# A change to a kernel

A Trainium2 kernel in Tile. Each change is traced through the code before it is run; then its result is given, and at the end why.

## The inputs

From the reference program:

~~~python
kernel_name = 'mk_adj_preln_d2_adj_64_eb52b3'
_drawn_inputs = setup_inputs
def setup_inputs(seed: int = 0):
    np.random.seed(seed)
    _w = jnp.asarray
    def _rec_inputs():
        import jax
        import jax.numpy as jnp
        _gk = jax.random.key(seed)
        x = -0.006082 + 1.001 * jax.random.normal(jax.random.fold_in(_gk, 1), (128, 128, 64), jnp.float32)
        _a = jax.random.bernoulli(jax.random.fold_in(_gk, 2), 0.0625, (128, 128, 128))
        _a = jnp.logical_or(_a, jnp.swapaxes(_a, -1, -2))
        _a = jnp.logical_or(_a, jnp.eye(128, dtype=bool))
        _af = _a.astype(jnp.float32)
        _af = _af * jax.random.uniform(jax.random.fold_in(_gk, 3), (128, 128, 128), jnp.float32, 0.05, 4.42607)
        adj = _af
        return x, adj
    x, adj = _rec_inputs()
    def _L0_gnn_setup():
        import jax, jax.numpy as jnp
        import numpy as np
        key = jax.random.key(seed)
        ks = jax.random.split(key, 6)
        B, N, F, H, O = (2, 512, 64, 192, 64)
        x = jax.random.normal(ks[0], (B, N, F), dtype=jnp.float32)
        adj = jax.random.normal(ks[1], (B, N, N), dtype=jnp.float32)
        W1 = jax.random.normal(ks[2], (2 * F, H), dtype=jnp.float32) * (1.0 / np.sqrt(2 * F))
        b1 = jax.random.normal(ks[3], (H,), dtype=jnp.float32) * 0.02
        W2 = jax.random.normal(ks[4], (H, O), dtype=jnp.float32) * (1.0 / np.sqrt(H))
        b2 = jax.random.normal(ks[5], (O,), dtype=jnp.float32) * 0.02
        return {'x': x, 'adj': adj, 'W1': W1, 'b1': b1, 'W2': W2, 'b2': b2}
    _L0_gnn_all = _L0_gnn_setup()
    _L0_gnn_in = {k: v for k, v in _L0_gnn_all.items() if k in ('W1', 'b1', 'W2', 'b2', )}
    del _L0_gnn_all
    def _L1_gnn_setup():
        import jax, jax.numpy as jnp
        import numpy as np
        B, N, F_IN, F_OUT = (32, 2048, 64, 64)
        key = jax.random.key(seed)
        k1, k2, k3 = jax.random.split(key, 3)
        vertices = jax.random.normal(k1, (B, N, F_IN), dtype=jnp.float32)
        g_mat = jax.random.uniform(k2, (B, N, N), dtype=jnp.float32)
        W = jax.random.normal(k3, (F_OUT, F_IN), dtype=jnp.float32) * (1.0 / np.sqrt(F_IN))
        return {'vertices': vertices, 'g_mat': g_mat, 'W': W}
    _L1_gnn_all = _L1_gnn_setup()
    _L1_gnn_in = {k: v for k, v in _L1_gnn_all.items() if k in ('W', )}
    del _L1_gnn_all
    return {
        "x": x,
        "adj": adj,
        "L0_gnn_W1": _L0_gnn_in["W1"],
        "L0_gnn_b1": _L0_gnn_in["b1"],
        "L0_gnn_W2": _L0_gnn_in["W2"],
        "L0_gnn_b2": _L0_gnn_in["b2"],
        "L1_gnn_W": _L1_gnn_in["W"],
    }
def setup_inputs(seed=0):
    import zlib
    import numpy as np
    out = dict(_drawn_inputs(seed))
    spreads = {}
    factors = {}
    for name, (base, spread) in spreads.items():
        noise = np.random.default_rng([zlib.crc32(name.encode()), seed]).standard_normal(out[name].shape)
        drawn = base * np.exp(spread * noise) if base else spread * noise
        out[name] = jnp.asarray(drawn.astype(out[name].dtype))
    for name, factor in factors.items():
        out[name] = (out[name] * factor).astype(out[name].dtype)
    return out
~~~

## The kernel

This version passes the check below. Parts that the changes do not touch are left out, as marked.

~~~python
from contextlib import ExitStack
import concourse.bass as bass
import concourse.tile as tile
from concourse import mybir
from concourse.masks import make_identity, make_upper_triangular
from concourse._compat import with_exitstack
F32 = mybir.dt.float32
F16 = mybir.dt.float16
BF16 = mybir.dt.bfloat16
I32 = mybir.dt.int32
AF = mybir.ActivationFunctionType
ALU = mybir.AluOpType
AX = mybir.AxisListType
PSUM = bass.MemoryType.PSUM
DRAM = bass.MemoryType.DRAM
P = 128
F = 64
H = 192
O = 64
EPS = 1e-5
G = 8
HG = 4
SIZES = (8, 24, 96)
ACT3 = (2,)
CAP = 8
RB = 47
BLK = ((0, 47), (47, 47), (94, 34))
SEGS = ((2, 106), (2, 72), (2, 38), (2, 20), (4, 8), (4, 2))
NT = 512
NEG = -32768.0
AT = dict(
    S2=(0.0, 1.0),
    S1B=(0.0, 1.0),
    S1A=(0.0, 1.0),
    permt=(0.25, 0.75),
    S4a=(0.3, 0.45, 0.7),
    S4b=(0.15, 0.45, 0.75),
    S4c=(0.5, 0.55, 0.65, 0.8, 0.9, 0.95),
    S0A1=(0.0, 0.4),
    S0B1=(0.4, 0.8),
    S1A1=(0.7, 0.8, 0.85, 0.9),
# ... lines 42 to 50 left out
def tile_kernel(ctx: ExitStack, tc: tile.TileContext, x, adj, W1, b1, W2, b2, W, out):
    nc = tc.nc
    B = x.shape[0]
    NGR = B // G
    NH = 2 * NGR
    sizes, left = [], B
# ... lines 57 to 61 left out
    first = [sum(sizes[:n]) // G for n in range(len(sizes))]
    batch_of = [n for n, z in enumerate(sizes) for _ in range(z // G)]
    const = ctx.enter_context(tc.tile_pool(name="const", bufs=1))
    dr = ctx.enter_context(tc.tile_pool(name="dr", bufs=2, space=DRAM))
    pctx = ctx.enter_context(ExitStack())
    pz = pctx.enter_context(tc.tile_pool(name="pz", bufs=3, space=PSUM))
    px = pctx.enter_context(tc.tile_pool(name="px", bufs=2, space=PSUM))
    def ct(shape, dt, name):
        return const.tile(shape, dt, tag=name, name=name)
    s0 = ctx.enter_context(tc.tile_pool(name="s0", bufs=2))
    prep = ctx.enter_context(tc.tile_pool(name="prep", bufs=1))
    work = ctx.enter_context(ExitStack())
    sp = work.enter_context(tc.tile_pool(name="sp", bufs=2))
    groups = [dict() for _ in range(NGR)]
    batches = [dict() for _ in sizes]
    def pt_(shape, dt, name, tag=None):
        return prep.tile(shape, dt, tag=tag or name, name=name)
    turn = [0, True]
    def misc(shape, dt, name):
        turn[0] += 1
        if turn[1] and turn[0] % 2:
            z = pz.tile([P, 2, 512], F32, tag="z", name=name)[:, 0, :]
            if dt != F32:
                z = z.bitcast(dt)
            n = 1
            for k in shape[1:]:
                n *= k
            z = z[0 : shape[0], 0:n]
            if len(shape) == 3:
                z = z.rearrange("p (a b) -> p a b", a=shape[1])
            elif len(shape) == 4:
                z = z.rearrange("p (a b c) -> p a b c", a=shape[1], b=shape[2])
            return z
        return px.tile(shape, dt, tag="px", name=name)
    ident = ct([P, P], F32, "ident")
# ... lines 97 to 101 left out
    nc.vector.memset(tri[0:64, 64:128], 0.0)
    nc.vector.scalar_tensor_tensor(tri, ident, POS0, tri, ALU.mult, ALU.add)
    half = ct([P, 2], F16, "half")
    nc.vector.memset(half, 0.0)
    nc.vector.memset(half[0:64, 0:1], 1.0)
    nc.vector.memset(half[64:128, 1:2], 1.0)
    iop = ct([P, 1], F32, "iop")
    nc.gpsimd.iota(iop, [[0, 1]], base=0, channel_multiplier=1, allow_small_or_imprecise_dtypes=True)
    ec = ct([P, 32], F16, "ec")
    nc.gpsimd.iota(ec, [[1, 32]], base=int(OV0 + POS0) + CAP + 1, channel_multiplier=0, allow_small_or_imprecise_dtypes=True)
    row16 = ct([P, P], F16, "row16")
    nc.gpsimd.iota(row16, [[1, P]], base=0, channel_multiplier=0, allow_small_or_imprecise_dtypes=True)
    big16 = ct([P, P], F16, "big16")
    nc.vector.tensor_scalar(big16, ident, 2048.0, None, ALU.mult)
    bd = ct([P, 3, G, G], F16, "bd")
    nc.gpsimd.memset(bd, 0.0)
    eps = ct([P, 1], F32, "eps")
    nc.gpsimd.memset(eps, EPS)
    seg_at, seg_e = [], []
    at = e = 0
    for c, w in SEGS:
        seg_at.append(at)
        seg_e.append(e)
        at += c * w
        e += c
    NE = e
    assert at <= NT
    NTU = at
    NM = 2 * CAP * P
    fli = ct([1, B], I32, "fli")
    tot = ct([1, 1], I32, "tot")
    flagD = tc.dram_tile([1, B], F32, name="flagD")
    def s0_load(t, i):
        d = groups[t]
        d["adj", i] = s0.tile([P, HG, P], F32, tag="adj", name=f"adj{t}_{i}", bufs=2)
        g = t * G + i * HG
        nc.sync.dma_start(d["adj", i], adj[g : g + HG].rearrange("b j k -> j b k"))
    def s0_adjt(t, i):
        d = groups[t]
        a = s0.tile([P, HG, P], F32, tag="adjT", name=f"adjT{t}_{i}", bufs=2)
        pt = misc([P, HG, P], F32, f"pt{t}_{i}")
        for q in range(HG):
            nc.tensor.transpose(pt[:, q, :], d["adj", i][:, q, :], ident)
        nc.scalar.activation(a, pt, AF.Copy)
        if i == 0:
            d["adjD"] = dr.tile([P, G, P], F32, tag="adjD", name=f"adjD{t}", bufs=NGR)
            d["WD"] = dr.tile([P, G, P], F16, tag="WD", name=f"WD{t}", bufs=NGR)
        nc.sync.dma_start(d["adjD"][:, i * HG : (i + 1) * HG, :], a)
        d["maskT", i] = s0.tile([P, HG, P], F16, tag="maskT", name=f"maskT{t}_{i}", bufs=2)
        nc.vector.tensor_scalar(d["maskT", i], a, 0.0, None, ALU.is_gt)
    def s0_w(t, i):
        d = groups[t]
        if t == 0:
            if i == 0:
                d["W"] = sp.tile([P, G, P], F16, tag="W", name=f"W{t}", bufs=2)
            w = d["W"][:, i * HG : (i + 1) * HG, :]
        else:
            w = s0.tile([P, HG, P], F16, tag="Ws", name=f"Ws{t}_{i}", bufs=2)
        pt = misc([P, HG, P], F32, f"pW{t}_{i}")
        for q in range(HG):
            nc.tensor.matmul(pt[:, q, :], d["maskT", i][:, q, :], tri, start=True, stop=True)
        nc.scalar.activation(w, pt, AF.Copy)
        if t > 0:
            nc.sync.dma_start(d["WD"][:, i * HG : (i + 1) * HG, :], w)
    def s0_x(t, i):
        n = batch_of[t]
        d, b, sb = groups[t], batches[n], sizes[n]
        k = t - first[n]
        if k == 0 and i == 0:
            b["X"] = s0.tile([P, sb, 2], F32, tag="X", name=f"X{t}", bufs=2)
        pt = misc([P, HG, 2], F32, f"pX{t}_{i}")
        for q in range(HG):
            nc.tensor.matmul(pt[:, q, :], d["maskT", i][:, q, :], half, start=True, stop=True)
        nc.vector.tensor_copy(b["X"][:, k * G + i * HG : k * G + (i + 1) * HG, :], pt)
    def s0_key(n):
        b, sb = batches[n], sizes[n]
        X = b["X"]
        T = s0.tile([P, sb, 2], F32, tag="T", name=f"T{n}", bufs=1)
        C = b["C"] = s0.tile([P, sb, 2], F32, tag="C", name=f"C{n}", bufs=1)
        nc.vector.tensor_scalar(T, X, float(CAP), float(CAP), ALU.max, ALU.subtract)
        nc.vector.tensor_scalar(C, X, float(CAP), None, ALU.min)
        b["f"] = s0.tile([P, sb], F16, tag="f", name=f"f{n}", bufs=2)
        nc.vector.tensor_scalar(b["f"], T[:, :, 0], OV0, None, ALU.add)
        o = b["o"] = s0.tile([P, sb], F32, tag="o", name=f"o{n}", bufs=1)
# ... lines 186 to 188 left out
        k1 = s0.tile([P, sb], F32, tag="k1", name=f"k1{n}", bufs=1)
        nc.vector.scalar_tensor_tensor(k1, C[:, :, 0], 16.0, C[:, :, 1], ALU.mult, ALU.add)
        nc.vector.scalar_tensor_tensor(k1, o, 256.0, k1, ALU.mult, ALU.add)
        key = s0.tile([P, sb], F32, tag="key", name=f"key{n}", bufs=1)
        nc.vector.tensor_scalar(key, k1, 128.0, iop, ALU.mult, ALU.add)
        pk = misc([sb, P], F32, f"pk{n}")
        nc.tensor.transpose(pk, key, ident)
        b["ks"] = s0.tile([sb, P], F32, tag="ks", name=f"ks{n}", bufs=1)
        nc.vector.tensor_copy(b["ks"], pk)
        b["st"] = s0.tile([sb, P], F32, tag="st", name=f"st{n}", bufs=1)
    def s0_sort(n, i):
        b = batches[n]
        s = b["st"][:, 8 * i : 8 * i + 8]
        nc.vector.max(out=s, in_=b["ks"])
        if i < P // 8 - 1:
            nc.vector.match_replace(
                out=b["ks"], in_to_replace=s, in_values=b["ks"], imm_value=-1.0
            )
    def s0_dec(n):
        b, sb = batches[n], sizes[n]
        ki = s0.tile([sb, P], I32, tag="ki", name=f"ki{n}", bufs=1)
        nc.vector.tensor_copy(ki, b["st"])
        di = s0.tile([sb, 4, P], I32, tag="di", name=f"di{n}", bufs=1)
# ... lines 212 to 217 left out
        df = s0.tile([sb, 4, P], F16, tag="df", name=f"df{n}", bufs=1)
        nc.vector.tensor_copy(df, di)
        b["df"] = df
        b["jD"] = dr.tile([sb, P], F16, tag="jD", name=f"jD{n}", bufs=2)
        nc.sync.dma_start(b["jD"], df[:, 0, :])
    def s0_ind(n, i):
        b, sb = batches[n], sizes[n]
        df = b["df"]
        if i == 0:
            b["ind"] = s0.tile([sb, NM + NT], F16, tag="ind", name=f"ind{n}", bufs=1)
            if NTU < NT:
                nc.vector.memset(b["ind"][:, NM + NTU :], 0.0)
        m = b["ind"][:, 0:NM].rearrange("p (e a r) -> p e a r", a=2, e=CAP)
        u = b["ind"][:, NM:]
        if i < CAP // 2:
            for e in (2 * i, 2 * i + 1):
                nc.vector.tensor_scalar(m[:, e, :, :], df[:, 1:3, :], float(e), None, ALU.is_le)
        else:
            i -= CAP // 2
            (c, w), a, e = SEGS[i], seg_at[i], seg_e[i]
            for k in range(c):
                nc.vector.tensor_scalar(
                    u[:, a + k * w : a + (k + 1) * w],
                    df[:, 3, 0:w],
                    float(e + k),
                    None,
                    ALU.is_le,
                )
    def s0_end(n):
        b, sb = batches[n], sizes[n]
        df = b["df"]
        if n > 0:
            b["iD"] = dr.tile([sb, NM + NT], F16, tag="iD", name=f"iD{n}", bufs=2)
            nc.sync.dma_start(b["iD"], b["ind"])
        else:
            for hf in range(2):
                r0 = 96 + hf * HG
                nc.sync.dma_start(MA[hf][2][r0 : r0 + HG, :], b["ind"][hf * HG : (hf + 1) * HG, :])
        dg = s0.tile([sb, P], BF16, tag="dg", name=f"dg{n}", bufs=1)
        nc.vector.tensor_tensor(dg, df[:, 1, :], df[:, 2, :], ALU.add)
        nc.vector.tensor_tensor(dg, dg, df[:, 3, :], ALU.add)
        b["gD"] = dr.tile([sb, P], BF16, tag="gD", name=f"gD{n}", bufs=2)
        nc.sync.dma_start(b["gD"], dg)
        over = s0.tile([sb, P], F16, tag="over", name=f"over{n}", bufs=1)
        nc.vector.tensor_tensor(over, df[:, 3, :], room[0:sb, :], ALU.subtract)
        fl = s0.tile([sb, 1], F32, tag="fl", name=f"fl{n}", bufs=1)
        nc.vector.tensor_reduce(fl, over, AX.X, ALU.max)
        g0 = first[n] * G
        nc.sync.dma_start(flagD[:, g0 : g0 + sb].rearrange("o g -> g o"), fl)
        if n == len(sizes) - 1:
            flf = s0.tile([1, B], F32, tag="flf", name="flf", bufs=1)
# ... lines 269 to 271 left out
    def s1_perm(t):
        d, b = groups[t], batches[batch_of[t]]
        i = t - first[batch_of[t]]
        jb = sp.tile([P, G, P], F16, tag="ov", name=f"jb{t}", bufs=1)
        nc.sync.dma_start(
            jb.rearrange("p g r -> p (g r)"),
            b["jD"][i * G : (i + 1) * G, :]
            .rearrange("g r -> (g r)")
            .unsqueeze(0)
            .to_broadcast([P, G * P]),
        )
        d["W"] = sp.tile([P, G, P], F16, tag="W", name=f"W{t}", bufs=2)
        nc.sync.dma_start(d["W"], d["WD"])
        d["perm"] = sp.tile([P, G, P], F16, tag="perm", name=f"perm{t}", bufs=2)
        nc.vector.tensor_scalar(d["perm"], jb, iop, None, ALU.is_equal)
    def s1_permt(t, i):
        d = groups[t]
        if i == 0:
            d["permT"] = sp.tile([P, G, P], BF16, tag="permT", name=f"permT{t}", bufs=2)
        pt = misc([P, HG, P], F16, f"pp{t}_{i}")
        for q in range(HG):
            nc.tensor.transpose(pt[:, q, :], d["perm"][:, i * HG + q, :], ident16)
        nc.scalar.activation(d["permT"][:, i * HG : (i + 1) * HG, :], pt, AF.Copy)
    def norm(src, name, n=G):
        shape = [P, n, F]
        def small(tag):
            return sp.tile([P, G], F32, tag=tag, name=f"{tag}{name}")[:, 0:n]
        def wide(tag):
            return sp.tile([P, G, F], F32, tag=tag, name=f"{tag}{name}", bufs=1)[:, 0:n, :]
        sm, mean = small("sm"), small("mean")
        nc.vector.tensor_reduce(sm, src, AX.X, ALU.add)
        nc.vector.tensor_scalar(mean, sm, 1.0 / F, None, ALU.mult)
        xc = wide("xc")
        nc.gpsimd.tensor_tensor(xc, src, mean.unsqueeze(2).to_broadcast(shape), ALU.subtract)
        sq = wide("sq")
        nc.scalar.activation(sq, xc, AF.Square)
        vs, sd, rs = small("vs"), small("sd"), small("rs")
        nc.vector.tensor_reduce(vs, sq, AX.X, ALU.add)
        nc.scalar.activation(sd, vs, AF.Sqrt, bias=eps, scale=1.0 / F)
        nc.vector.reciprocal(rs, sd)
        nc.gpsimd.tensor_tensor(xc, xc, rs.unsqueeze(2).to_broadcast(shape), ALU.mult)
        return xc
    def s1_load(t):
        d = groups[t]
        d["x"] = sp.tile([P, G, F], F32, tag="x", name=f"x{t}", bufs=1)
        nc.sync.dma_start(d["x"], x[t * G : (t + 1) * G].rearrange("b n f -> n b f"))
    def s1_norm(t):
        d = groups[t]
        xn = norm(d["x"], f"a{t}")
        d["hp"] = sp.tile([P, G, 2, F], F16, tag="hp", name=f"hp{t}", bufs=1)
        nc.scalar.activation(d["hp"][:, :, 0, :], xn, AF.Relu)
        nc.vector.scalar_tensor_tensor(
            d["hp"][:, :, 1, :], xn, 0.0, d["hp"][:, :, 0, :], ALU.max, ALU.subtract
        )
    def s1_ht(t, hf, q):
        d = groups[t]
        if q == 0:
            d["hT", hf] = sp.tile([P, HG, 2, P], F16, tag="hT", name=f"hT{t}_{hf}", bufs=2)
        pt = misc([P, 2, 2, P], F32, f"ph{t}_{hf}_{q}")
        for i in range(2):
            g = hf * HG + 2 * q + i
            l = d["hp"][:, g, :, :].rearrange("p a f -> p (a f)")
            nc.tensor.matmul(pt[:, i, 0, :], l, ident16, start=True, stop=True)
            nc.tensor.matmul(pt[:, i, 1, :], l, d["perm"][:, g, :], start=True, stop=True)
        nc.scalar.activation(d["hT", hf][:, 2 * q : 2 * q + 2, :, :], pt, AF.Copy)
    def s1_ac(t, hf, q):
        d = groups[t]
        if q == 0:
            d["pt", hf] = sp.tile([P, 2, 2, HG, H], F16, tag="pt", name=f"pt{t}_{hf}", bufs=3)
        o = d["pt", hf][:, :, :, q, :]
        pp = misc([P, 2, H], F32, f"pac{t}_{hf}_{q}")
        for i, w in ((0, wC), (1, wA)):
            for p in range(2):
                nc.tensor.matmul(
                    pp[:, i, :], d["hT", hf][:, q, i, :], w[:, p, :], start=p == 0, stop=p == 1
                )
        nc.scalar.activation(o[:, 0], pp, AF.Copy)
        nc.vector.tensor_tensor(o[:, 1], pp, o[:, 0], ALU.subtract)
    def s1_stack(t, hf):
        d, b = groups[t], batches[batch_of[t]]
        hh = 2 * t + hf
        src = d["pt", hf]
        cs = d["CS", hf] = sp.tile([P, 2, HG, H], F16, tag="CS", name=f"CS{t}_{hf}", bufs=3)
        for p in range(2):
            for kb in range(2):
                nc.sync.dma_start(
                    cs[p * 64 : (p + 1) * 64, kb, :, :], src[kb * 64 : (kb + 1) * 64, p, 0, :, :]
                )
            for i, (r0, n) in enumerate(BLK):
                nc.sync.dma_start(
                    AS[hh % 3][p * RB : p * RB + n, i, :, :], src[r0 : r0 + n, p, 1, :, :]
                )
    def s1_silence(t, hf):
        b = batches[batch_of[t]]
        hh = 2 * t + hf
        g0 = (t - first[batch_of[t]]) * G + hf * HG
        r0 = 96 + (hh % 3) * HG
        if t == 0:
            return
        nc.sync.dma_start(MA[hh % 2][2][r0 : r0 + HG, :], b["iD"][g0 : g0 + HG, :])
    def s2_wt(t):
        d, b = groups[t], batches[batch_of[t]]
        i = t - first[batch_of[t]]
        ov = sp.tile([P, G, P], F16, tag="ov", name=f"ov{t}", bufs=1)
        thr = POS0 + CAP + 1
        nc.vector.tensor_scalar(ov[:, :, 0:64], d["W"][:, :, 0:64], thr, OV0, ALU.is_ge, ALU.mult)
        nc.vector.scalar_tensor_tensor(
# ... lines 379 to 385 left out
        d["WT"] = sp.tile([P, G, P], F16, tag="WT", name=f"WT{t}", bufs=2)
        nc.vector.tensor_tensor(d["WT"], ov, d["W"], ALU.add)
    def s2_pos(t, hf, q):
        d = groups[t]
        if q == 0:
            d["pn", hf] = sp.tile([P, 2, HG, P], F16, tag="pn", name=f"pn{t}_{hf}", bufs=1)
        pt = misc([P, 2, 2, P], F32, f"pm{t}_{hf}_{q}")
        for i in range(2):
            g = hf * HG + 2 * q + i
            nc.tensor.matmul(pt[:, 0, i, :], d["W"][:, g, :], d["perm"][:, g, :], start=True, stop=True)
            nc.tensor.matmul(pt[:, 1, i, :], d["WT"][:, g, :], d["perm"][:, g, :], start=True, stop=True)
        nc.scalar.activation(d["pn", hf][:, :, 2 * q : 2 * q + 2, :], pt, AF.Copy)
        if q == 1:
            d["pm", hf] = sp.tile([P, 2, HG, P], F16, tag="pm", name=f"pm{t}_{hf}", bufs=2)
            for kb in range(2):
                for p in range(2):
                    nc.sync.dma_start(
                        d["pm", hf][p * 64 : (p + 1) * 64, kb, :, :],
                        d["pn", hf][kb * 64 : (kb + 1) * 64, 0, :, :],
                    )
    def s2_main(t, hf, b):
        d = groups[t]
        o = sp.tile([P, 2, 2, HG, P], F16, tag="OH", name=f"OH{t}_{hf}_{b}", bufs=8)
        d["OH", hf, b] = o
        for i in range(2):
            nc.vector.tensor_scalar(
                o[:, i], d["pm", hf], POS0 + 2 * b + i + 1, None, ALU.is_equal
            )
    def s2_tail(t, hf):
        d = groups[t]
        o = sp.tile([P, HG, NT], F16, tag="OH", name=f"OH{t}_{hf}_4", bufs=8)
# ... lines 417 to 439 left out
        m, u, _ = MA[(2 * t + hf) % 2]
# ... lines 441 to 480 left out
    def emit(ops_list):
        n = max(len(o) for o in ops_list)
        for i in range(n):
            for ops in ops_list:
                if i < len(ops):
                    o, l, r, st = ops[i]
                    nc.tensor.matmul(o, l, r, start=st, stop=i == len(ops) - 1)
    def bank(unit, b):
        t, hf, u = unit["id"]
        z = pz.tile([P, 2, 512], F32, tag="z", name=f"z{t}_{hf}_{u}_{b}")
# ... lines 491 to 501 left out
        if b < 2 or (b == 2 and u in ACT3):
            acc = sp.tile(
# ... lines 504 to 524 left out
    def fold(unit):
        t, hf, u = unit["id"]
        d = groups[t]
        if "F0" not in d:
            d["F0"] = sp.tile([P, G, P], F32, tag="F0", name=f"F0_{t}", bufs=1)
            d["F1"] = sp.tile([P, G // 2, P], F32, tag="F1", name=f"F1_{t}", bufs=1)
# ... lines 531 to 541 left out
    def s4_load(t, g0, n):
        d, b = groups[t], batches[batch_of[t]]
        i = (t - first[batch_of[t]]) * G + g0
        d["D"] = sp.tile([3, G, P], BF16, tag="D", name=f"D{t}_{g0}", bufs=1)
# ... lines 546 to 549 left out
        d["x1"] = sp.tile([P, G, F], F32, tag="x1", name=f"x1{t}_{g0}", bufs=2)
        i = t * G + g0
        nc.sync.dma_start(d["x1"][:, 0:n, :], x[i : i + n].rearrange("b n f -> n b f"))
        d["adjL"] = sp.tile([P, G, P], F32, tag="adjL", name=f"adjL{t}_{g0}", bufs=1)
        nc.sync.dma_start(d["adjL"][:, 0:n, :], d["adjD"][:, g0 : g0 + n, :])
    def s4_y(t, g0, n):
        d = groups[t]
        py = misc([P, n, O], F32, f"py{t}_{g0}")
        for g in range(n):
            o = py[:, g, :]
            if g % 2 == 0:
                q = (g0 + g) // 2
                nc.tensor.matmul(py[:, g : g + 2, :].rearrange("p g o -> p (g o)"), d["F1"][:, q, :], w2b, start=g == 0, stop=False)
            nc.tensor.matmul(o, d["F0"][:, g0 + g, :], w2a, start=False, stop=False)
            nc.tensor.matmul(o, d["D"][:, g, :], b2p[0:3, :], start=False, stop=g == n - 1)
        y = sp.tile([P, 3, 512], BF16, tag="y3", name=f"y3{t}_{g0}", bufs=1)
        r = sp.tile([P, 512], F32, tag="sq", name=f"yres{t}_{g0}", bufs=1)
        pf = py.rearrange("p g o -> p (g o)")
        c = slice(0, n * O)
        nc.scalar.activation(y[:, 0, c], pf, AF.Copy)
        nc.vector.tensor_tensor(r[:, c], pf, y[:, 0, c], ALU.subtract)
        nc.scalar.activation(y[:, 1, c], r[:, c], AF.Copy)
        nc.gpsimd.tensor_tensor(y[:, 2, c], r[:, c], y[:, 1, c], ALU.subtract)
        d["y3"] = y
    def s4_x1(t, g0, n):
        d = groups[t]
        pu = misc([P, n, F], F32, f"pu{t}_{g0}")
        for g in range(n):
            for p in range(3):
                nc.tensor.matmul(
                    pu[:, g, :],
                    d["permT"][:, g0 + g, :],
                    d["y3"][:, p, g * 64 : (g + 1) * 64],
                    start=p == 0,
                    stop=p == 2,
                )
        d["x1"] = d["x1"][:, 0:n, :]
        nc.vector.tensor_tensor(d["x1"], pu, d["x1"], ALU.add)
    def s4_norm(t, g0, n):
        d = groups[t]
        xn = norm(d["x1"], f"b{t}_{g0}", n)
        nc.scalar.activation(xn, xn, AF.Relu)
        d["h2"] = xn
    def s4_agg(t, g0, n):
        d = groups[t]
        pg = misc([P, n // 2, P], F32, f"pg{t}_{g0}")
        for g in range(n):
            s = slice((g % 2) * F, (g % 2 + 1) * F)
            nc.tensor.matmul(
                pg[s, g // 2, :], d["h2"][:, g, :], d["adjL"][:, g, :], start=True, stop=True
            )
        d["ag"] = sp.tile([P, G // 2, P], F32, tag="yT", name=f"ag{t}_{g0}", bufs=1)
        nc.scalar.activation(d["ag"][:, 0 : n // 2, :], pg, AF.Copy)
    def s4_out(t, g0, n):
        d = groups[t]
        po = misc([P, n // 2, P], F32, f"po{t}_{g0}")
        for q in range(n // 2):
            nc.tensor.matmul(po[:, q, :], d["ag"][:, q, :], wlt, start=True, stop=True)
        ot = d["x1"].rearrange("p g f -> p (g f)")
        nc.vector.tensor_tensor(ot, po.rearrange("p q r -> p (q r)"), ot, ALU.add)
        i = t * G + g0
        nc.sync.dma_start(out[i : i + n].rearrange("b n o -> n b o"), d["x1"])
    def r0_key(i):
        b = batches[0]
        d = groups[0]
        if i == 0:
            d["perm"] = sp.tile([P, G, P], F16, tag="perm", name="perm0", bufs=2)
        ac = s0.tile([P, 2, HG], F16, tag="kac", name=f"kac{i}", bufs=2)
        hs = slice(i * HG, (i + 1) * HG)
        C, o = b["C"], b["o"]
        nc.vector.scalar_tensor_tensor(ac[:, 0, :], o[:, hs], 16.0, C[:, hs, 0], ALU.mult, ALU.add)
        nc.vector.tensor_scalar(ac[:, 1, :], C[:, hs, 1], 128.0, iop, ALU.mult, ALU.add)
        key = s0.tile([P, HG], F32, tag="key0", name=f"key0{i}", bufs=2)
        nc.vector.scalar_tensor_tensor(key, ac[:, 0, :], 2048.0, ac[:, 1, :], ALU.mult, ALU.add)
        pk = misc([P, HG, P], F32, f"pkb{i}")
        for q in range(HG):
            for p, m in ((0, big16), (1, ident16)):
                nc.tensor.matmul(
                    pk[:, q, :],
                    ac[:, p, q : q + 1].to_broadcast([P, P]),
                    m,
                    start=q == 0 and p == 0,
                    stop=q == HG - 1 and p == 1,
                )
        cmp = s0.tile([P, HG, P], F16, tag="Ws", name=f"cmp{i}", bufs=2)
        nc.vector.tensor_tensor(cmp, pk, key.unsqueeze(2).to_broadcast([P, HG, P]), ALU.is_gt)
        rank = s0.tile([P, HG], F32, tag="rank", name=f"rank{i}", bufs=2)
        nc.vector.tensor_reduce(rank, cmp, AX.X, ALU.add)
        for q in range(HG):
            nc.vector.tensor_scalar(
                d["perm"][:, i * HG + q, :], row16, rank[:, q : q + 1], None, ALU.is_equal
            )
    def r0_counts():
        b, d = batches[0], groups[0]
        C, o = b["C"], b["o"]
        v = bd.rearrange("p q g m -> p q (g m)")
        n = G * G
        for q in range(2):
            nc.vector.tensor_copy(v[:, q, 0 : n : G + 1], C[:, :, q])
        nc.vector.tensor_copy(v[:, 2, 0 : n : G + 1], o)
        pd = misc([G, 3, P], F32, "pdf")
        for q in range(3):
            for g in range(G):
                nc.tensor.matmul(
                    pd[:, q, :],
                    bd[:, q, g, :],
                    d["perm"][:, g, :],
                    start=q == 0 and g == 0,
                    stop=q == 2 and g == G - 1,
                )
        df = s0.tile([G, 4, P], F16, tag="df", name="df0", bufs=1)
        nc.vector.tensor_copy(df[:, 1:4, :], pd)
        b["df"] = df
    def S0A(t):
        L = []
        for i in range(2):
            L.append(lambda i=i: s0_load(t, i))
            L.append(lambda i=i: s0_adjt(t, i))
            L.append(lambda i=i: s0_w(t, i))
            L.append(lambda i=i: s0_x(t, i))
        return L
    def S0B(n):
        L = []
        if n > 0:
            L = [lambda: s0_key(n)]
            for i in range(P // 8):
                L.append(lambda i=i: s0_sort(n, i))
            L.append(lambda: s0_dec(n))
        for i in range(CAP // 2 + len(SEGS)):
            L.append(lambda i=i: s0_ind(n, i))
        L.append(lambda: s0_end(n))
        return L
    def S1A(t):
        return [
            lambda: s1_load(t),
            lambda: s1_perm(t),
            lambda: s1_norm(t),
            lambda: s2_wt(t),
        ]
    def S1B(t, hf):
        L = []
        for q in range(HG // 2):
            L.append(lambda q=q: s1_ht(t, hf, q))
        for q in range(HG):
            L.append(lambda q=q: s1_ac(t, hf, q))
        L.append(lambda: s1_stack(t, hf))
        return L
    def S2(t, hf):
        L = [lambda: s1_silence(t, hf)]
        for q in range(HG // 2):
            L.append(lambda q=q: s2_pos(t, hf, q))
        for b in range(4):
            L.append(lambda b=b: s2_main(t, hf, b))
        L.append(lambda: s2_tail(t, hf))
        return L
    def S4(t, g0=0, n=G):
        fs = (s4_load, s4_y, s4_x1, s4_norm, s4_agg, s4_out)
        return [lambda f=f: f(t, g0, n) for f in fs]
    def run(L):
        for f in L:
            f()
    for i in range(2):
        s0_load(0, i)
    s1_load(0)
    AS = [ct([P, 3, HG, H], F16, f"AS{i}") for i in range(3)]
    for t in AS:
        nc.gpsimd.memset(t[0:64], 0.0)
    def quiet_rows(i):
        nc.scalar.activation(
            AS[i][96:128],
            ident[96:128, 96 + i * HG : 96 + (i + 1) * HG]
            .unsqueeze(1)
            .unsqueeze(3)
            .to_broadcast([32, 3, HG, H]),
            AF.Copy,
            scale=NEG,
        )
    quiet_rows(0)
    wa = pt_([P, H], F32, "wa")
    wb = pt_([P, H], F32, "wb")
    w1 = pt_([P, H], F32, "w1")
    b1b = pt_([P, H], F32, "b1b")
    nc.sync.dma_start(w1, W1)
    nc.sync.dma_start(b1b, b1.unsqueeze(0).to_broadcast([P, H]))
    for i in range(2):
        s = slice(i * F, (i + 1) * F)
        nc.sync.dma_start(wb[s, :], W1[F : 2 * F, :])
        nc.sync.dma_start(wa[s, :], W1[0:F, :])
    for i in range(2):
        s0_adjt(0, i)
        s0_x(0, i)
        s0_w(0, i)
    s0_key(0)
    for i in range(2):
        r0_key(i)
    s1_norm(0)
    s2_wt(0)
    eights = pt_([P, 1], F32, "eights")
    nc.vector.memset(eights, 8.0)
    aw = pt_([P, H], F32, "aw")
    nc.vector.scalar_tensor_tensor(aw, w1, -1.0, w1, ALU.mult, ALU.max)
    pb = misc([P, H], F32, "pb")
    nc.tensor.matmul(pb, eights.to_broadcast([P, P]), aw, start=True, stop=True)
    nc.vector.scalar_tensor_tensor(aw, b1b, -1.0, b1b, ALU.mult, ALU.max)
    nc.vector.tensor_tensor(aw, pb, aw, ALU.add)
    nc.vector.tensor_scalar(aw, aw, 2.0**-100, None, ALU.max)
    ex = aw.bitcast(I32)
    nc.vector.tensor_scalar(ex, ex, 0x7F800000, None, ALU.bitwise_and)
    sc = pt_([P, H], F32, "sc")
    nc.vector.tensor_scalar(sc.bitcast(I32), ex, -1.0, float(267 << 23), ALU.mult, ALU.add)
    def split2(hi, lo, src):
        nc.vector.tensor_copy(hi, src)
        nc.vector.tensor_tensor(lo, src, hi, ALU.subtract)
    wA = ct([P, 2, H], F16, "wA")
    wC = ct([P, 2, H], F16, "wC")
    nc.vector.tensor_tensor(wa, wa, wb, ALU.add)
    nc.vector.tensor_tensor(wa, wa, sc, ALU.mult)
    split2(wA[:, 0, :], wA[:, 1, :], wa)
    nc.vector.scalar_tensor_tensor(wb, wb, -1.0, sc, ALU.mult, ALU.mult)
    split2(wC[:, 0, :], wC[:, 1, :], wb)
    nc.vector.tensor_tensor(b1b, b1b, sc, ALU.mult)
    bh = pt_([P, 2, H], F16, "bh")
    split2(bh[:, 0, :], bh[:, 1, :], b1b)
    bpat = pt_([P, H], F16, "bpat")
    nc.vector.tensor_scalar(bpat, bh[:, 0, :], ident[:, 2 * RB : 2 * RB + 1], None, ALU.mult)
    nc.vector.scalar_tensor_tensor(
        bpat, bh[:, 1, :], ident[:, 2 * RB + 1 : 2 * RB + 2], bpat, ALU.mult, ALU.add
    )
    def bias_rows(t):
        nc.vector.tensor_copy(
            t[64:96], bpat[64:96, :].unsqueeze(1).unsqueeze(1).to_broadcast([32, 3, HG, H])
        )
    bias_rows(AS[0])
    pat = pt_([P, P], F16, "pat")
    ones2 = pt_([P, 1], F32, "ones2")
    nc.vector.tensor_tensor(
        ones2, ident[:, 2 * RB : 2 * RB + 1], ident[:, 2 * RB + 1 : 2 * RB + 2], ALU.add
    )
    for c0, n in BLK:
        nc.vector.tensor_tensor(pat[:, c0 : c0 + n], ident[:, 0:n], ident[:, RB : RB + n], ALU.add)
    nc.vector.tensor_scalar(pat, pat, ones2, None, ALU.add)
    MA = []
    for i in range(2):
        t = ct([P, NM + NT], F16, f"MA{i}")
        nc.vector.tensor_copy(
            t[:, 0:NM].rearrange("p (a r) -> p a r", r=P),
            pat.unsqueeze(1).to_broadcast([P, 2 * CAP, P]),
        )
        u = t[:, NM:]
        for (c, w), a in zip(SEGS, seg_at):
            nc.vector.tensor_copy(
                u[:, a : a + c * w].rearrange("p (c w) -> p c w", c=c),
                pat[:, 0:w].unsqueeze(1).to_broadcast([P, c, w]),
            )
        MA.append((t[:, 0:NM].rearrange("p (a r) -> p a r", r=P), u, t))
    for q in range(HG // 2):
        s2_pos(0, 0, q)
    r0_counts()
    run(S1B(0, 0))
    room = ct([P, P], F16, "room")
    nc.vector.memset(room, 0.0)
    for c, w in SEGS:
        nc.vector.tensor_scalar(room[:, 0:w], room[:, 0:w], float(c), None, ALU.add)
    run(S0B(0))
    run(S2(0, 0)[1 + HG // 2 :])
    for i in (1, 2):
        quiet_rows(i)
        bias_rows(AS[i])
    run(S1B(0, 1))
    b2b = pt_([P, O], F32, "b2b")
    w2a = ct([P, O], F32, "w2a")
    w2b = ct([P, P], F32, "w2b")
    wl = pt_([P, P], F32, "wl", "wb")
    wlt = ct([P, P], F32, "wlt")
    nc.vector.memset(w2b, 0.0)
    nc.vector.memset(wl, 0.0)
    nc.sync.dma_start(b2b, b2.unsqueeze(0).to_broadcast([P, O]))
    nc.sync.dma_start(w2a, W2[0:P, :])
    for i in range(2):
        s = slice(i * F, (i + 1) * F)
        nc.sync.dma_start(w2b[s, s], W2[P:H, :])
        nc.sync.dma_start(wl[s, s], W)
    si = pt_([P, P + P], F32, "si", "w1")
    nc.vector.tensor_scalar(si.bitcast(I32)[:, 0:H], ex, 1.0, float(13 << 23), ALU.mult, ALU.subtract)
    nc.vector.tensor_copy(si[:, H:], si[:, P:H])
# ... lines 835 to 858 left out
    plan = [[] for _ in range(NH)]
    def put(hh, L, at):
        plan[hh] += list(zip(at, L))
    def even(n, a=0.0, b=1.0):
        return [a + (b - a) * (i + 0.5) / n for i in range(n)]
    for hh in range(NH):
        t, hf = divmod(hh, 2)
        if hh + 1 < NH:
            L = S2((hh + 1) // 2, (hh + 1) % 2)
            put(hh, L, even(len(L), *AT["S2"]))
        if hh + 2 < NH and hh > 0:
            L = S1B((hh + 2) // 2, (hh + 2) % 2)
            put(hh, L, even(len(L), *AT["S1B"]))
        if hf == 1 and t + 2 < NGR:
            L = S1A(t + 2)
            put(hh, L, even(len(L), *AT["S1A" if t + 2 != first[-1] else "S1A2"]))
        if hf == 0:
            put(hh, [lambda t=t, i=i: s1_permt(t, i) for i in range(2)], AT["permt"])
        if t > 0:
            L = S4(t - 1)
            if hf == 0:
                put(hh, L[:3], AT["S4a"])
            else:
                put(hh, L[3:], AT["S4b"])
        if hh == NH - 1:
            put(hh, S4(t, 0, HG), AT["S4c"])
    if len(sizes) > 1:
        L = [f for t in range(first[1], first[1] + sizes[1] // G) for f in S0A(t)]
        put(0, L, even(len(L), *AT["S0A1"]))
        L = S0B(1)
        put(0, L, even(len(L), *AT["S0B1"]))
        put(0, S1A(1), AT["S1A1"])
        L = S1B(1, 0)
        put(0, L, even(len(L), *AT["S1B1"]))
    if len(sizes) > 2:
        L = [f for t in range(first[2], NGR) for f in S0A(t)]
        h1 = AT["h1"]
        for i in range(h1):
            k0, k1 = (j * len(L) // h1 for j in (i, i + 1))
            M = L[k0:k1]
            put(1 + i, M, even(len(M), *AT["S0A2"]))
        L = S0B(2)
        put(h1 + 1, L, even(len(L), *AT["S0B2"]))
    prev = None
    for t in range(NGR):
        for hf in range(2):
            merged = sorted(plan[2 * t + hf], key=lambda a: a[0])
            steps = []
            for u in range(3):
# ... lines 908 to 926 left out
    fb = ctx.enter_context(tc.tile_pool(name="fb", bufs=1))
    pf = ctx.enter_context(tc.tile_pool(name="pf", bufs=1, space=PSUM))
    pj = ctx.enter_context(tc.tile_pool(name="pj", bufs=2, space=PSUM))
    def ft(shape, name, dt=F32, bufs=1):
        return fb.tile(shape, dt, tag=name, name=f"fb_{name}", bufs=bufs)
    def dense_norm(src, h):
        sm = ft([P, 1], "sm")
        nc.vector.tensor_reduce(sm, src, AX.X, ALU.add)
# ... lines 935 to 937 left out
        sq = ft([P, F], "sq")
# ... lines 939 to 942 left out
        nc.scalar.activation(sd, vs, AF.Sqrt, bias=eps, scale=1.0 / F)
# ... lines 944 to 946 left out
    def dense(g):
# ... lines 948 to 966 left out
        pa = pf.tile([P, P], F32, tag="pa", name="fb_pa")
# ... lines 968 to 970 left out
        pa = pf.tile([P, P], F32, tag="pa", name="fb_pa2")
# ... lines 972 to 976 left out
        pb = pf.tile([P, 2, H], F32, tag="pb", name="fb_pb")
        nc.tensor.matmul(pb[:, 0, :], hT, wsum, start=True, stop=True)
        nc.tensor.matmul(pb[:, 1, :], hT, wlow, start=True, stop=True)
        A = ft([P, H], "A")
        nc.vector.tensor_tensor(A, pb[:, 0, :], bias1, ALU.add)
        C = ft([P, H], "C")
        nc.vector.tensor_copy(C, pb[:, 1, :])
        hm0 = pf.tile([P, P], F32, tag="hm0", name="fb_hm0")
        hm1 = pf.tile([F, P], F32, tag="hm1", name="fb_hm1")
        for j in range(P):
            z = pj.tile([P, H], F32, tag="z", name=f"fb_z{j}")
# ... lines 988 to 997 left out
        py = pf.tile([P, P], F32, tag="pa", name="fb_py")
# ... lines 999 to 1005 left out
        pg = pf.tile([P, P], F32, tag="pa", name="fb_pg")
# ... lines 1007 to 1009 left out
        po = pf.tile([P, P], F32, tag="pa", name="fb_po")
# ... lines 1011 to 1020 left out
_INS = ["x", "adj", "L0_gnn_W1", "L0_gnn_b1", "L0_gnn_W2", "L0_gnn_b2", "L1_gnn_W"]
_OUTS = [((128, 128, 64), "float32")]
def kernel(**inputs):
# ... lines 1024 to 1030 left out
    for name in _INS:
        a = _np.ascontiguousarray(inputs[name])
        arrays[f"in_{name}_dram"] = a
        args.append(nc.dram_tensor(f"in_{name}_dram", a.shape, _mybir.dt.from_np(a.dtype), kind="ExternalInput").ap())
    for i, (shape, dtype) in enumerate(_OUTS):
        dt = _mybir.dt.from_np(_np.dtype(dtype))
        args.append(nc.dram_tensor(f"out_{i}_dram", shape, dt, kind="ExternalOutput").ap())
# ... lines 1038 to 1043 left out
~~~

## The check

Each version is built for the chip and then run in the instruction-level simulator with its race detector on. The run must end, and the outputs must be finite and agree with the reference within bounds. A version can fail by a data race, a semaphore race, a deadlock, NaN or inf, wrong values, a read of memory that it has not written, or a refusal by the build. The simulator fills memory that was never written with NaN and refuses most reads of bytes that still belong to an earlier tile. Tile gives a tile its slot at its first write; tiles of one tag take their slots in the order in which the code first writes them, while other ready work may be reordered; a deadlock over slots is found when the kernel is built.

## Change 1, to the kernel above

~~~diff
--- before.py
+++ after.py
@@ -31,8 +31,8 @@
 AT = dict(
     S2=(0.0, 1.0),
     S1B=(0.0, 1.0),
-    S1A=(0.0, 1.0),
-    permt=(0.25, 0.75),
+    S1A=(0.2, 1.0),
+    permt=(0.05, 0.15),
     S4a=(0.3, 0.45, 0.7),
     S4b=(0.15, 0.45, 0.75),
     S4c=(0.5, 0.55, 0.65, 0.8, 0.9, 0.95),
@@ -113,6 +113,8 @@
     nc.gpsimd.iota(row16, [[1, P]], base=0, channel_multiplier=0, allow_small_or_imprecise_dtypes=True)
     big16 = ct([P, P], F16, "big16")
     nc.vector.tensor_scalar(big16, ident, 2048.0, None, ALU.mult)
+    one16 = ct([P, 1], F16, "one16")
+    nc.vector.memset(one16, 1.0)
     bd = ct([P, 3, G, G], F16, "bd")
     nc.gpsimd.memset(bd, 0.0)
     eps = ct([P, 1], F32, "eps")
@@ -235,6 +237,14 @@
         else:
             i -= CAP // 2
             (c, w), a, e = SEGS[i], seg_at[i], seg_e[i]
+            if c * w < 40:
+                nc.vector.tensor_tensor(
+                    u[:, a : a + c * w].rearrange("g (c w) -> g c w", c=c),
+                    df[:, 3, 0:w].unsqueeze(1).to_broadcast([sb, c, w]),
+                    row16[0:sb, e : e + c].unsqueeze(2).to_broadcast([sb, c, w]),
+                    ALU.is_le,
+                )
+                return
             for k in range(c):
                 nc.vector.tensor_scalar(
                     u[:, a + k * w : a + (k + 1) * w],
@@ -287,7 +297,7 @@
     def s1_permt(t, i):
         d = groups[t]
         if i == 0:
-            d["permT"] = sp.tile([P, G, P], BF16, tag="permT", name=f"permT{t}", bufs=2)
+            d["permT"] = sp.tile([P, G, P], F32, tag="permT", name=f"permT{t}", bufs=1)
         pt = misc([P, HG, P], F16, f"pp{t}_{i}")
         for q in range(HG):
             nc.tensor.transpose(pt[:, q, :], d["perm"][:, i * HG + q, :], ident16)
@@ -319,10 +329,9 @@
         d = groups[t]
         xn = norm(d["x"], f"a{t}")
         d["hp"] = sp.tile([P, G, 2, F], F16, tag="hp", name=f"hp{t}", bufs=1)
-        nc.scalar.activation(d["hp"][:, :, 0, :], xn, AF.Relu)
-        nc.vector.scalar_tensor_tensor(
-            d["hp"][:, :, 1, :], xn, 0.0, d["hp"][:, :, 0, :], ALU.max, ALU.subtract
-        )
+        nc.scalar.activation(xn, xn, AF.Relu)
+        nc.scalar.activation(d["hp"][:, :, 0, :], xn, AF.Copy)
+        nc.gpsimd.tensor_tensor(d["hp"][:, :, 1, :], xn, d["hp"][:, :, 0, :], ALU.subtract)
     def s1_ht(t, hf, q):
         d = groups[t]
         if q == 0:
@@ -358,7 +367,7 @@
                     cs[p * 64 : (p + 1) * 64, kb, :, :], src[kb * 64 : (kb + 1) * 64, p, 0, :, :]
                 )
             for i, (r0, n) in enumerate(BLK):
-                nc.sync.dma_start(
+                (nc.gpsimd if hh == 0 else nc.sync).dma_start(
                     AS[hh % 3][p * RB : p * RB + n, i, :, :], src[r0 : r0 + n, p, 1, :, :]
                 )
     def s1_silence(t, hf):
@@ -562,27 +571,15 @@
                 nc.tensor.matmul(py[:, g : g + 2, :].rearrange("p g o -> p (g o)"), d["F1"][:, q, :], w2b, start=g == 0, stop=False)
             nc.tensor.matmul(o, d["F0"][:, g0 + g, :], w2a, start=False, stop=False)
             nc.tensor.matmul(o, d["D"][:, g, :], b2p[0:3, :], start=False, stop=g == n - 1)
-        y = sp.tile([P, 3, 512], BF16, tag="y3", name=f"y3{t}_{g0}", bufs=1)
-        r = sp.tile([P, 512], F32, tag="sq", name=f"yres{t}_{g0}", bufs=1)
-        pf = py.rearrange("p g o -> p (g o)")
-        c = slice(0, n * O)
-        nc.scalar.activation(y[:, 0, c], pf, AF.Copy)
-        nc.vector.tensor_tensor(r[:, c], pf, y[:, 0, c], ALU.subtract)
-        nc.scalar.activation(y[:, 1, c], r[:, c], AF.Copy)
-        nc.gpsimd.tensor_tensor(y[:, 2, c], r[:, c], y[:, 1, c], ALU.subtract)
-        d["y3"] = y
+        d["y"] = sp.tile([P, G, O], F32, tag="y", name=f"y{t}_{g0}", bufs=1)
+        nc.scalar.activation(d["y"][:, 0:n, :], py, AF.Copy)
     def s4_x1(t, g0, n):
         d = groups[t]
         pu = misc([P, n, F], F32, f"pu{t}_{g0}")
         for g in range(n):
-            for p in range(3):
-                nc.tensor.matmul(
-                    pu[:, g, :],
-                    d["permT"][:, g0 + g, :],
-                    d["y3"][:, p, g * 64 : (g + 1) * 64],
-                    start=p == 0,
-                    stop=p == 2,
-                )
+            nc.tensor.matmul(
+                pu[:, g, :], d["permT"][:, g0 + g, :], d["y"][:, g, :], start=g == 0, stop=g == n - 1
+            )
         d["x1"] = d["x1"][:, 0:n, :]
         nc.vector.tensor_tensor(d["x1"], pu, d["x1"], ALU.add)
     def s4_norm(t, g0, n):
@@ -632,9 +629,12 @@
                     stop=q == HG - 1 and p == 1,
                 )
         cmp = s0.tile([P, HG, P], F16, tag="Ws", name=f"cmp{i}", bufs=2)
-        nc.vector.tensor_tensor(cmp, pk, key.unsqueeze(2).to_broadcast([P, HG, P]), ALU.is_gt)
+        nc.vector.tensor_tensor(cmp, pk, key.unsqueeze(2).to_broadcast([P, HG, P]), ALU.is_lt)
+        pr = misc([P, HG], F32, f"prk{i}")
+        for q in range(HG):
+            nc.tensor.matmul(pr[:, q : q + 1], cmp[:, q, :], one16, start=q == 0, stop=q == HG - 1)
         rank = s0.tile([P, HG], F32, tag="rank", name=f"rank{i}", bufs=2)
-        nc.vector.tensor_reduce(rank, cmp, AX.X, ALU.add)
+        nc.vector.tensor_copy(rank, pr)
         for q in range(HG):
             nc.vector.tensor_scalar(
                 d["perm"][:, i * HG + q, :], row16, rank[:, q : q + 1], None, ALU.is_equal
@@ -658,15 +658,20 @@
                     stop=q == 2 and g == G - 1,
                 )
         df = s0.tile([G, 4, P], F16, tag="df", name="df0", bufs=1)
-        nc.vector.tensor_copy(df[:, 1:4, :], pd)
+        nc.scalar.activation(df[:, 1:4, :], pd, AF.Copy)
         b["df"] = df
-    def S0A(t):
-        L = []
-        for i in range(2):
-            L.append(lambda i=i: s0_load(t, i))
-            L.append(lambda i=i: s0_adjt(t, i))
-            L.append(lambda i=i: s0_w(t, i))
-            L.append(lambda i=i: s0_x(t, i))
+    def S0A(ts):
+        U = [(t, i) for t in ts for i in range(2)]
+        L = [lambda u=u: s0_load(*u) for u in U[:2]]
+        for k, u in enumerate(U):
+            L.append(lambda u=u: s0_adjt(*u))
+            if k + 2 < len(U):
+                L.append(lambda u=U[k + 2]: s0_load(*u))
+            if k > 0:
+                L.append(lambda u=U[k - 1]: s0_w(*u))
+                L.append(lambda u=U[k - 1]: s0_x(*u))
+        L.append(lambda: s0_w(*U[-1]))
+        L.append(lambda: s0_x(*U[-1]))
         return L
     def S0B(n):
         L = []
@@ -711,20 +716,20 @@
     for i in range(2):
         s0_load(0, i)
     s1_load(0)
+    warm = pt_([P, 1], F32, "warm")
+    nc.scalar.activation(warm, eps, AF.Sqrt)
     AS = [ct([P, 3, HG, H], F16, f"AS{i}") for i in range(3)]
-    for t in AS:
-        nc.gpsimd.memset(t[0:64], 0.0)
-    def quiet_rows(i):
-        nc.scalar.activation(
-            AS[i][96:128],
-            ident[96:128, 96 + i * HG : 96 + (i + 1) * HG]
-            .unsqueeze(1)
-            .unsqueeze(3)
-            .to_broadcast([32, 3, HG, H]),
-            AF.Copy,
-            scale=NEG,
-        )
-    quiet_rows(0)
+    nc.gpsimd.memset(AS[0][0:96], 0.0)
+    nc.scalar.activation(
+        AS[0][96:128],
+        ident[96:128, 96 : 96 + HG].unsqueeze(1).unsqueeze(3).to_broadcast([32, 3, HG, H]),
+        AF.Copy,
+        scale=NEG,
+    )
+    nc.gpsimd.memset(AS[1], 0.0)
+    nc.sync.dma_start(AS[2], AS[1])
+    for i in (1, 2):
+        nc.sync.dma_start(AS[i][96 + i * HG : 96 + (i + 1) * HG], AS[0][96 : 96 + HG])
     wa = pt_([P, H], F32, "wa")
     wb = pt_([P, H], F32, "wb")
     w1 = pt_([P, H], F32, "w1")
@@ -747,27 +752,28 @@
     eights = pt_([P, 1], F32, "eights")
     nc.vector.memset(eights, 8.0)
     aw = pt_([P, H], F32, "aw")
-    nc.vector.scalar_tensor_tensor(aw, w1, -1.0, w1, ALU.mult, ALU.max)
+    nc.scalar.activation(aw, w1, AF.Abs)
+    ab = pt_([P, H], F32, "sc")
+    nc.scalar.activation(ab, b1b, AF.Abs)
     pb = misc([P, H], F32, "pb")
     nc.tensor.matmul(pb, eights.to_broadcast([P, P]), aw, start=True, stop=True)
-    nc.vector.scalar_tensor_tensor(aw, b1b, -1.0, b1b, ALU.mult, ALU.max)
-    nc.vector.tensor_tensor(aw, pb, aw, ALU.add)
+    nc.vector.tensor_tensor(aw, pb, ab, ALU.add)
     nc.vector.tensor_scalar(aw, aw, 2.0**-100, None, ALU.max)
     ex = aw.bitcast(I32)
     nc.vector.tensor_scalar(ex, ex, 0x7F800000, None, ALU.bitwise_and)
     sc = pt_([P, H], F32, "sc")
     nc.vector.tensor_scalar(sc.bitcast(I32), ex, -1.0, float(267 << 23), ALU.mult, ALU.add)
     def split2(hi, lo, src):
-        nc.vector.tensor_copy(hi, src)
-        nc.vector.tensor_tensor(lo, src, hi, ALU.subtract)
+        nc.scalar.activation(hi, src, AF.Copy)
+        nc.gpsimd.tensor_tensor(lo, src, hi, ALU.subtract)
     wA = ct([P, 2, H], F16, "wA")
     wC = ct([P, 2, H], F16, "wC")
-    nc.vector.tensor_tensor(wa, wa, wb, ALU.add)
+    nc.gpsimd.tensor_tensor(wa, wa, wb, ALU.add)
     nc.vector.tensor_tensor(wa, wa, sc, ALU.mult)
     split2(wA[:, 0, :], wA[:, 1, :], wa)
     nc.vector.scalar_tensor_tensor(wb, wb, -1.0, sc, ALU.mult, ALU.mult)
     split2(wC[:, 0, :], wC[:, 1, :], wb)
-    nc.vector.tensor_tensor(b1b, b1b, sc, ALU.mult)
+    nc.gpsimd.tensor_tensor(b1b, b1b, sc, ALU.mult)
     bh = pt_([P, 2, H], F16, "bh")
     split2(bh[:, 0, :], bh[:, 1, :], b1b)
     bpat = pt_([P, H], F16, "bpat")
@@ -775,11 +781,11 @@
     nc.vector.scalar_tensor_tensor(
         bpat, bh[:, 1, :], ident[:, 2 * RB + 1 : 2 * RB + 2], bpat, ALU.mult, ALU.add
     )
-    def bias_rows(t):
-        nc.vector.tensor_copy(
-            t[64:96], bpat[64:96, :].unsqueeze(1).unsqueeze(1).to_broadcast([32, 3, HG, H])
+    for t in AS:
+        nc.sync.dma_start(
+            t[2 * RB : 2 * RB + 2].rearrange("p b g h -> p (b g) h"),
+            bpat[2 * RB : 2 * RB + 2, :].unsqueeze(1).to_broadcast([2, 3 * HG, H]),
         )
-    bias_rows(AS[0])
     pat = pt_([P, P], F16, "pat")
     ones2 = pt_([P, 1], F32, "ones2")
     nc.vector.tensor_tensor(
@@ -791,30 +797,27 @@
     MA = []
     for i in range(2):
         t = ct([P, NM + NT], F16, f"MA{i}")
+        MA.append((t[:, 0:NM].rearrange("p (a r) -> p a r", r=P), t[:, NM:], t))
+    m, u, t = MA[0]
+    nc.vector.tensor_copy(m, pat.unsqueeze(1).to_broadcast([P, 2 * CAP, P]))
+    for (c, w), a in zip(SEGS, seg_at):
         nc.vector.tensor_copy(
-            t[:, 0:NM].rearrange("p (a r) -> p a r", r=P),
-            pat.unsqueeze(1).to_broadcast([P, 2 * CAP, P]),
+            u[:, a : a + c * w].rearrange("p (c w) -> p c w", c=c),
+            pat[:, 0:w].unsqueeze(1).to_broadcast([P, c, w]),
         )
-        u = t[:, NM:]
-        for (c, w), a in zip(SEGS, seg_at):
-            nc.vector.tensor_copy(
-                u[:, a : a + c * w].rearrange("p (c w) -> p c w", c=c),
-                pat[:, 0:w].unsqueeze(1).to_broadcast([P, c, w]),
-            )
-        MA.append((t[:, 0:NM].rearrange("p (a r) -> p a r", r=P), u, t))
+    nc.sync.dma_start(MA[1][2][:, 0 : NM + NTU], t[:, 0 : NM + NTU])
     for q in range(HG // 2):
         s2_pos(0, 0, q)
     r0_counts()
     run(S1B(0, 0))
+    if len(sizes) > 1:
+        run(S0A(range(first[1], first[1] + sizes[1] // G)))
     room = ct([P, P], F16, "room")
     nc.vector.memset(room, 0.0)
     for c, w in SEGS:
         nc.vector.tensor_scalar(room[:, 0:w], room[:, 0:w], float(c), None, ALU.add)
     run(S0B(0))
     run(S2(0, 0)[1 + HG // 2 :])
-    for i in (1, 2):
-        quiet_rows(i)
-        bias_rows(AS[i])
     run(S1B(0, 1))
     b2b = pt_([P, O], F32, "b2b")
     w2a = ct([P, O], F32, "w2a")
@@ -872,7 +875,7 @@
         if hf == 1 and t + 2 < NGR:
             L = S1A(t + 2)
             put(hh, L, even(len(L), *AT["S1A" if t + 2 != first[-1] else "S1A2"]))
-        if hf == 0:
+        if hf == 1:
             put(hh, [lambda t=t, i=i: s1_permt(t, i) for i in range(2)], AT["permt"])
         if t > 0:
             L = S4(t - 1)
@@ -883,15 +886,13 @@
         if hh == NH - 1:
             put(hh, S4(t, 0, HG), AT["S4c"])
     if len(sizes) > 1:
-        L = [f for t in range(first[1], first[1] + sizes[1] // G) for f in S0A(t)]
-        put(0, L, even(len(L), *AT["S0A1"]))
         L = S0B(1)
         put(0, L, even(len(L), *AT["S0B1"]))
         put(0, S1A(1), AT["S1A1"])
         L = S1B(1, 0)
         put(0, L, even(len(L), *AT["S1B1"]))
     if len(sizes) > 2:
-        L = [f for t in range(first[2], NGR) for f in S0A(t)]
+        L = S0A(range(first[2], NGR))
         h1 = AT["h1"]
         for i in range(h1):
             k0, k1 = (j * len(L) // h1 for j in (i, i + 1))
~~~

### Trace

1. Hunks in order.
- `AT`: `S1A` starts at 0.2; `permt` at 0.05, 0.15.
- `one16`: new const [128,1] F16.
- `s0_ind`: segments with `c*w < 40` use one broadcast `tensor_tensor`.
- `s1_permt`: tag `permT` becomes F32, bufs=1.
- `s1_norm`: in-place Relu, ScalarE copy, GpSimd subtract.
- `s1_stack`: `AS` DMAs for `hh == 0` issue from GpSimd.
- `s4_y`, `s4_x1`: tag `y` F32 replaces `y3`/`yres`; one fp32 matmul per graph, one group.
- `r0_key`: `is_lt`, rank by matmul into `pr`.
- `r0_counts`: the copy moves to ScalarE.
- `S0A`: pipelined over (t, i); tags `adj`, `adjT`, `maskT`, `Ws`, `X`.
- `warm`; `AS` built by memset and DMA.
- `aw`, `ab` (tag `sc`), `split2`, and two products change engines.
- Bias rows by DMA; `MA[1]` copied from `MA[0]`.
- `S0A` of batch 1 runs in the prologue; `permt` moves to `hf == 1`.

2. `s0_ind`. The products `c*w` are 212, 144, 76, 40, 32, 8, so only (4,8) and (4,2) take the new path. `seg_e` is 0, 2, 4, 6, 8, 12. `row16[0:sb, 8:12]` holds 8..11 and `row16[0:sb, 12:16]` holds 12..15, equal to `e + k`. Both inputs start at partition 0. The values are unchanged.

3. One slot of `permT`: can it deadlock or lose its writer? `s1_permt(t)` sits in hh=2t+1 at 0.05 and 0.15. The reader `s4_x1(t)` is `L[2]` of `S4(t)` in hh=2t+2 at 0.7. The next write is in hh=2t+3.
- t=0: write hh=1, read hh=2, next write hh=3.
- t=7: write hh=15, read hh=16.
- t=15: write hh=31 at 0.05/0.15; `S4(15,0,HG)` reads at 0.65; the last read of `permT14` was in hh=30.
The second half of t=15 lies in left-out lines 908 to 926. Each write follows the previous tile's reader in program order, so the single slot is free.

4. The later read of `perm` (bufs=2). `perm{t}` is now read in hh=2t+1 up to 0.15. `perm{t+2}` takes the same slot and is written by `s1_perm`, item 1 of 4 in `S1A(t+2)`, at 0.2+0.8·1.5/4 = 0.5. The read at 0.15 precedes it. For t+2 = `first[-1]` = 4 the times come from `AT["S1A2"]`, which is left out (lines 42 to 50). For hh=5 (t=2) a write before 0.15 would need the slot that `perm2` still holds; the printed lines do not show such a value.

5. `s4_x1` accumulation. `pu` is [128,8,64] fp32 = 2048 B, one bank. `start=g == 0` clears the bits of the whole bank on all four quadrants. The Trainium skill, "PSUM — Partial Sum Buffer", states that a later matmul without the first flag overwrites where the bit is clear. Columns g·64..g·64+63 are disjoint, so g=1..7 overwrite. Both operands are F32; the permutation holds 0 and 1 exactly. `y[:, 0:n]` is written for the same n that is read. Space per partition: `permT` 2×2048 becomes 1×4096; `y3` 3072 becomes `y` 2048. No growth.

6. `r0_key`. `pk[p,q,j]` = 2048·ac0[j] + ac1[j] = key[j]. `cmp[p,q,j]` = key[j] < key[p]. The matmul contracts over p: `pr[j,q]` = count of p with key[p] > key[j]. The old rank of node p was the count of j with key[j] > key[p]. These are the same function. `pr` columns 0..3 are disjoint in one bank, started once. `one16` is written by the memset before use; both operands are F16.

7. `s1_norm`: hi = f16(relu(xn)), lo = relu(xn) − hi, as before. GpSimd reads only SBUF here and in `split2`, `wa`, `b1b`. The one PSUM operand, `pb`, stays on VectorE. The GpSimd writes of `wide("xc")` and `hp` are tile accesses that Tile tracks.

8. `S0A` slots, U = (1,0),(1,1),(2,0),(2,1),(3,0),(3,1). Order: load U0, load U1, adjt U0, load U2, adjt U1, load U3, w U0, x U0, adjt U2, and so on. `adj` has two slots: load U2 follows adjt U0, the last reader of its slot. `maskT` has two slots: adjt U2 follows w U0 and x U0. At k=5 adjt U5 follows w/x U3, then w/x U4, then the tail w/x U5. `d["WD"]` is created in adjt (t,0) before w (t,0). `X` has two slots: `X0` and `X1`. `Ws` tiles `cmp0`, `cmp1` are consumed in `r0_key` before. `adjD`, `WD` are DRAM tiles with bufs=NGR. No cycle arises.

9. `AS` contents.
- `AS[0]`: rows 0..95 zero, rows 96..127 from `ident`: row 96+g is NEG at graph g, rows 100..127 zero.
- `AS[1]`: zero; rows 100..103 receive `AS[0][96:100]`. Old: row 100+g NEG at g. Equal.
- `AS[2]`: copied from `AS[1]` while still zero in program order; rows 104..107 receive the same rows. The copy's read and the later write into `AS[1]` are a tracked write-after-read.
- Bias: old rows 64..95 took `bpat`, which is zero except rows 94 and 95. New: rows 94, 95 by DMA, [2,12,192] on both sides, the rest zero. The Trainium skill, "DMA: Bandwidth & Descriptors", allows a source to repeat; the zero step stays inside the partition.
`s1_stack` writes rows up to 47+47 = 94, exclusive, so the bias rows survive. The GpSimd DMAs are F16 to F16 copies.

10. Tag `sc` with one slot. `ab` is written by `activation(ab, b1b, AF.Abs)` and read last by `tensor_tensor(aw, pb, ab, ALU.add)`. `sc` is first written three lines later from `ex`, which depends on that add. The slot, [128,192] F32 in both cases, is released in time. `aw` is read by the matmul before the add overwrites it. Abs equals max(−x, x); the Trainium skill, "ScalarE: Activation LUTs", lists abs in every table set with a 1 ULP budget, and only the exponent bits of the sum are kept.

11. `MA[1]`. NTU = 212+144+76+40+32+8 = 512 = NT, so the DMA covers all 2048+512 = 2560 columns, and the copies wrote all of them. Does `MA[1]` inherit indicator rows of `MA[0]`? The copy is traced before `run(S0B(0))`, where `s0_end` writes rows 96..99 of `MA[0]` and 100..103 of `MA[1]`. It reads only the pattern, and the later write waits on it.

12. `r0_counts`: ScalarE reads PSUM fp32 [8,3,128] from partition 0 and writes F16 small integers, exact. `warm` reads `eps`, written by the earlier memset, and nothing reads it.

13. Weighing. No certain fault is found. The open items are the left-out `S1A2` times, the left-out step merging, and the builder's acceptance of `AF.Abs` and the mixed-dtype GpSimd subtracts. The riskiest new access is the single `permT` slot with the delayed `perm` read; it is closed by `if hf == 1:` with `permt=(0.05, 0.15)` ahead of `s1_perm` at 0.5 and behind `s4_x1` of the previous half-step. The version is expected to pass.

Verdict before the run: it passes the check (chance of passing: 77 in 100).

### Result

The version passed the check.

## Why change 1 passed

A near version read memory that it had not written, or went out of bounds:

~~~text
RuntimeError: Attempt to read data for sbuf tensor AS0_120 (id: 23) accessed memory that's partially uninitialized
~~~

From that version to this one:

~~~diff
--- before.py
+++ after.py
@@ -720,5 +720,5 @@
     nc.scalar.activation(warm, eps, AF.Sqrt)
     AS = [ct([P, 3, HG, H], F16, f"AS{i}") for i in range(3)]
-    nc.gpsimd.memset(AS[0][0:64], 0.0)
+    nc.gpsimd.memset(AS[0][0:96], 0.0)
     nc.scalar.activation(
         AS[0][96:128],
~~~

The weak place is the fill of `AS[0]`. The old kernel zeroed `t[0:64]`, and `bias_rows` wrote `t[64:96]` whole. The change drops `bias_rows` for a DMA into `t[2 * RB : 2 * RB + 2]`, rows 94 and 95 only, so rows 64..93 need another writer.

`s1_stack` writes `AS[hh % 3][p * RB : p * RB + n, i, :, :]`. Blocks 0 and 1 have n = 47 and cover rows 0..93. Block 2 has n = 34 and covers rows 0..33 and 47..80. Rows 81..93 of block 2, 13 rows, get no data from it. `nc.gpsimd.memset(AS[0][0:96], 0.0)` supplies them. `AS[1]` is zeroed whole and `AS[2]` is copied from it, so both are covered.

The near version kept `AS[0][0:64]`, which fills the gap at rows 34..46 but not 81..93, and stopped on `AS0_120` "partially uninitialized". The message names no instruction; the reader is likely a matmul in the left-out lines that spans those rows.

The rule comes from the message: in this kernel, every byte of `AS[0]` that a read spans needs an earlier writer. The rows come from the code. Neither version was run on a chip, and the simulator pass settles nothing there.

The trace in hindsight. The forecast was right. Step 9 decided it with "rows 0..95 zero", though it never counted the gap at rows 81..93 of block 2, and step 13 ranked `permT` as the riskiest access instead.

Step 1 is false in "two products change engines": one is the sum `tensor_tensor(wa, wa, wb, ALU.add)`, and one is the product `b1b, b1b, sc, ALU.mult`. Step 10 miscounts in "three lines later": the first write of `sc` is the fifth line after the add, and the third instruction after it; the conclusion about the slot stands.

Steps 3 and 4 rested on left-out lines (the second half of t=15, the `S1A2` times), as did "nothing reads it" in step 12. The result settles, for the build and the simulator, those times, the step merging, `AF.Abs` and the mixed-dtype GpSimd subtracts.

To carry over. When a wide write into a tile is replaced by a narrower one, list the rows that the old write covered and find a writer for each, block by block, with the shortest block of a ragged split such as `BLK` counted by itself.
